# A change to a kernel

A Trainium2 kernel in raw Bass. Each change is traced through the code before it is run; then its result is given, and at the end why.

## The inputs

From the reference program:

~~~python
kernel_name = 'mk_gnn_ffn_d4_gnn_r32_2f7deb'
~~~

The reference program's inputs, by name, type and shape:

~~~text
x: float32 [625, 256]
src: int32 [10000]
dst: int32 [10000]
edge_type_2: int32 [10000]
L0_gnn_W_l: float32 [256, 256]
L0_gnn_W_r: float32 [256, 256]
L0_gnn_b_r: float32 [256]
L0_ffn_ln1_w: float32 [256]
L0_ffn_ln2_w: float32 [256]
L0_ffn_wq: float32 [256, 256]
L0_ffn_wk: float32 [128, 256]
L0_ffn_wv: float32 [128, 256]
L0_ffn_wo: float32 [256, 256]
L0_ffn_router_w: float32 [8, 256]
L0_ffn_w1: float32 [8, 682, 256]
L0_ffn_w2: float32 [8, 256, 682]
L0_ffn_w3: float32 [8, 682, 256]
L1_gnn_W_rel: float32 [2, 256, 256]
L1_gnn_b_rel: float32 [2, 256]
L1_gnn_W_ih: float32 [1024, 256]
L1_gnn_b_ih: float32 [1024]
L1_gnn_b_hh: float32 [1024]
L1_gnn_W1: float32 [128, 256]
L1_gnn_b1: float32 [128]
L1_gnn_W2: float32 [128, 128]
L1_gnn_b2: float32 [128]
L1_gnn_W3: float32 [256, 128]
L1_gnn_b3: float32 [256]
L1_ffn_gamma: float32 [256]
L1_ffn_beta: float32 [256]
L1_ffn_Wr: float32 [256, 8]
L1_ffn_br: float32 [8]
L1_ffn_W1: float32 [8, 256, 512]
L1_ffn_b1: float32 [8, 512]
L1_ffn_W2: float32 [8, 512, 256]
L1_ffn_b2: float32 [8, 256]
L2_gnn_W_u: float32 [8, 256]
L2_gnn_b_u: float32 [8]
L2_gnn_W_v: float32 [8, 256]
L2_ffn_router_w: float32 [8, 256]
L2_ffn_w1: float32 [8, 256, 256]
L2_ffn_b1: float32 [8, 256]
L2_ffn_w2: float32 [8, 256, 256]
L2_ffn_b2: float32 [8, 256]
L3_gnn_dWl1: float32 [3, 256, 256]
L3_gnn_dWr1: float32 [3, 256, 256]
L3_gnn_db1: float32 [3, 256]
L3_gnn_dWl2: float32 [3, 256, 256]
L3_gnn_dWr2: float32 [3, 256, 256]
L3_gnn_db2: float32 [3, 256]
L3_gnn_pool_w: float32 [3, 256]
L3_gnn_uWl1: float32 [2, 256, 256]
L3_gnn_uWr1: float32 [2, 256, 256]
L3_gnn_ub1: float32 [2, 256]
L3_gnn_uWl2: float32 [2, 256, 256]
L3_gnn_uWr2: float32 [2, 256, 256]
L3_gnn_ub2: float32 [2, 256]
L3_ffn_W1: float32 [256, 1024]
L3_ffn_b1: float32 [1024]
L3_ffn_Wg: float32 [1024, 8]
L3_ffn_bg: float32 [8]
L3_ffn_Wd: float32 [8, 1024, 256]
L3_ffn_bd: float32 [8, 256]
~~~

## The kernel

This version passes the check below. Parts that the changes do not touch are left out, as marked.

~~~python
from contextlib import ExitStack
import numpy as np
import concourse.bass as bass
from concourse import mybir
F32 = mybir.dt.float32
BF16 = mybir.dt.bfloat16
F16 = mybir.dt.float16
I32 = mybir.dt.int32
ALU = mybir.AluOpType
ACT = mybir.ActivationFunctionType
AX = mybir.AxisListType
N = 625
D = 256
E = 10000
TP = 125
NT = N // TP
KD = D // 128
NX = 8
HID0 = 682
M0 = -(-HID0 // 128)
FULL0 = HID0 // 128 * 128
REST0 = HID0 - FULL0
SPLIT = 64
TAIL0 = SPLIT + REST0
ET = E // TP
GE = 2
NG = ET // GE
HALVES = ((0, 375), (375, 250))
HALF_TILES = ((0, 3), (3, 5))
LEVELS = (625, 313, 157, 79)
SLOTS = 128
PICKS = {0: 2, 1: 2, 3: 1}
BLOCKS = {L: NX + (k * N - NX) // SLOTS for L, k in PICKS.items()}
MOST = max(BLOCKS.values())
WIDE0 = KD * (2 * FULL0 + TAIL0)
HID1 = 512
M1 = HID1 // 128
# ... lines 38 to 47 stand in the diff
def rounds(L, i):
    b = i % AHEAD[L]
    earlier = sum(len(range(b, BLOCKS[M], AHEAD[M])) for M in PICKS if M < L and b < AHEAD[M])
    return 16 * (earlier + i // AHEAD[L] + 1)
def loads(L, i):
    b = i % BUFFERS[L]
    earlier = sum(len(range(b, BLOCKS[M], BUFFERS[M])) for M in BUFFERS if M < L and b < BUFFERS[M])
    return 16 * (earlier + i // BUFFERS[L] + 1)
NEG = -1.0e30
def tiles(n):
    return [(t, t * TP, min(TP, n - t * TP)) for t in range(-(-n // TP))]
class Fields:
    def __init__(self, *fields):
        self.at, self.size = {}, 0
        for name, width in fields:
            self.at[name] = (self.size, width)
            self.size += width
    def __call__(self, tensor, name, parts=128):
        a, w = self.at[name]
        return tensor[0:parts, a:a + w]
CONST = Fields(("ident", 128), ("ones", 128), ("iota", 626), ("cos", NT * 64), ("sin", NT * 64),
               ("causal", TP), ("before", TP), ("before8", 64), ("groups", 2 * NG), ("cummean", 3 * 313))
ROWS = Fields(("l0_b_r", D), ("l1_b_rel", 2 * D), ("l1_b3", D))
ROWS3 = Fields(*[(f"l3_db{k}_{i}", D) for i in range(3) for k in (1, 2)],
              *[(f"l3_ub{k}_{i}", D) for i in range(2) for k in (1, 2)])
COLS = Fields(("ln1_w", KD), ("ln2_w", KD), ("b_rel", 2 * KD), ("b_ih", 6), ("b_hh", 6), ("g_b1", 1), ("g_b2", 1),
              ("gamma", KD), ("beta", KD), ("l3_b1", 8), ("b_u", 1), ("l1_br", 1), ("l3_bg", 1))
W0 = Fields(("wl", KD * D), ("wr", KD * D), ("wqkv", KD * 512), ("wo", KD * D), ("router", KD * NX))
W1 = Fields(("w_rel", 2 * KD * D), ("w_ih", KD * 768), ("w1", KD * 128), ("w2", 128), ("w3", D))
# ... lines 77 to 80 left out
def build(nc, io, out):
    with ExitStack() as ctx:
        def sb(name, shape, dt=F32):
            return ctx.enter_context(nc.sbuf_tensor(name, shape, dt))
        def sem(name):
            return ctx.enter_context(nc.semaphore(name))
# ... lines 87 to 96 left out
        XN = sb("XN", [TP, NT, D])
# ... lines 98 to 102 left out
        MB = sb("MB", [128, NT * N])
# ... lines 104 to 116 left out
            sem(x) for x in ("patterns_out", "patterns_ready", "groups_in", "tables_in"))
        src_in, dst_in, means_ready, var_taken, root_added, rms_ready = (
            sem(x) for x in ("src_in", "dst_in", "means_ready", "var_taken", "root_added", "rms_ready"))
        power = sb("power", [TP, NT])
        scratch = sb("scratch", [TP, 2 * NT * NX * NX])
        power_set, cell_in, tanh_in, tanh_in_read, tanh_out = (
            sem(x) for x in ("power_set", "cell_in", "tanh_in", "tanh_in_read", "tanh_out"))
        A0T = arena[0:TP, 0:NT * N].rearrange("p (t n) -> p t n", t=NT)
        A1T = arena[0:TP, NT * N:2 * NT * N].rearrange("p (t n) -> p t n", t=NT)
        AR = (A0T, A1T)
        PS = ctx.enter_context(nc.psum_tensor("PS", [128, 8, 512], F32))
        PF = PS[:, :, :].rearrange("p b n -> p (b n)")
        ident = CONST(const, "ident")
        ones = CONST(const, "ones")
        def wv(tensor, fields, name, k):
            return fields(tensor, name).rearrange("p (k n) -> p k n", k=k)
        const_in, w0_in, x_in, type_in, small_in, gnn3_in, w1_3_in = (
            sem(n) for n in ("const_in", "w0_in", "x_in", "type_in", "small_in", "gnn3_in", "w1_3_in"))
        slot_in = [sem(f"slot_in{b}") for b in range(2)]
        out_done = sem("out_done")
        act_full, act_free = sem("act_full"), sem("act_free")
        dve_full, dve_free = sem("dve_full"), sem("dve_free")
        chain = sem("chain")
        onehots, edge_mm = ([sem(f"{x}{d}") for d in range(NT)] for x in ("onehots", "edge_mm"))
        adj_full, adj_copied, adj_copied_act = sem("adj_full"), sem("adj_copied"), sem("adj_copied_act")
        assert GE * NG == ET
        var_ready, rstd_ready = sem("var_ready"), sem("rstd_ready")
        xn_ready = sem("xn_ready")
# ... lines 145 to 150 stand in the diff
        hid_full, hid_free, y_full, y_used = ({L: sem(f"{x}{L}") for L in (2,)}
                                              for x in ("hid_full", "hid_free", "y_full", "y_used"))
        silu_ready = sem("silu_ready")
        bsum_ready, gates_ready, cell_tanh, cell_ready = (
            sem(x) for x in ("bsum_ready", "gates_ready", "cell_tanh", "cell_ready"))
        wuv_ready, u_full, u_out, shift_ready, gat_exp, larger_ready, gat_tr, gat_pt = (
            sem(x) for x in ("wuv_ready", "u_full", "u_out", "shift_ready", "gat_exp", "larger_ready", "gat_tr",
                             "gat_pt"))
        gat_out, gat_sums, gat_turned, gat_y, gat_taken = (
            sem(x) for x in ("gat_out", "gat_sums", "gat_turned", "gat_y", "gat_taken"))
        u_in = [sem(f"u_in{b}") for b in range(2)]
        pattern_ready, numbered = sem("pattern_ready"), sem("numbered")
        chosen_ready, slots_ready, rows_ready, spill_ready, flat_out = (
            sem(x) for x in ("chosen_ready", "slots_ready", "rows_ready", "spill_ready", "flat_out"))
        xs_full, xs_taken, ys_full, ys_taken = ({L: sem(f"{x}{L}") for L in PICKS}
                                                for x in ("xs_full", "xs_taken", "ys_full", "ys_taken"))
        xs_in, ys_out = ([sem(f"{x}{b}") for b in range(max(AHEAD.values()))] for x in ("xs_in", "ys_out"))
        mixed_in = [sem(f"mixed_in{t}") for t in range(NT)]
        pair_full, pair_taken = sem("pair_full"), sem("pair_taken")
        wide_in, narrow_in = ([sem(f"{x}{b}") for b in range(2)] for x in ("wide_in", "narrow_in"))
        expert_in = [sem(f"expert_in{b}") for b in range(max(BUFFERS.values()))]
        left_taken, gnn3_used = sem("left_taken"), sem("gnn3_used")
        act1_full, act1_taken = sem("act1_full"), sem("act1_taken")
        router_in = sem("router_in")
        skip_ready, msg_ready = sem("skip_ready"), sem("msg_ready")
        rows_in, x_biased, skip_biased = sem("rows_in"), sem("x_biased"), sem("skip_biased")
        proj_full, proj_taken, inv_ready, scaled_ready = (
            sem(x) for x in ("proj_full", "proj_taken", "inv_ready", "scaled_ready"))
# ... lines 179 to 216 left out
        vv = view(MB, NT * 384, TP, NT, 128)
# ... lines 218 to 237 left out
        XL = {1: view(MB, 0, TP, 3, D), 2: view(MB, 768, TP, 2, D), 3: view(MB, 1280, TP, 1, D)}
# ... lines 239 to 306 left out
        hidden_turned = {}
# ... lines 308 to 326 left out
        def _(pe):
# ... lines 328 to 333 left out
            def dve_bank():
                if n["v"] >= 4:
                    pe.wait_ge(dve_free, n["v"] - 3)
                n["v"] += 1
                return 4 + (n["v"] - 1) % 4
            def emptied():
                pe.wait_ge(act_free, n["a"])
                pe.wait_ge(dve_free, n["v"])
            def stay_busy(bank, times):
                for _ in range(times):
                    pe.matmul(PS[:, bank, 0:128], ident, ident, start=True, stop=True)
            def transposes(src, rows_=N, wait=True, busy=0):
                ts = tiles(rows_)
                for part in (ts[:4], ts[4:]):
# ... lines 348 to 350 left out
                    if part[0][0] == 0:
                        stay_busy(banks[0], busy)
                    for t, c0, c in part:
# ... lines 354 to 356 left out
                        mm = [pe.transpose(PS[:, banks[k], c0 - part[0][1]:c0 - part[0][1] + c],
                                           src[0:c, t, k * 128:(k + 1) * 128], ident[0:c, 0:c]) for k in range(KD)]
# ... lines 359 to 475 left out
                    base = 3 * (d % 2)
                    def edge_tile(q):
                        for m in range(NT):
                            mm = pe.matmul(PS[0:TP, base + m // 2, m % 2 * 2 * TP:(m % 2 + 1) * 2 * TP],
                                           src_hot[d % 2][:, q, m * TP:(m + 1) * TP], dst_hot[d % 2][:, q, :],
                                           start=False, stop=False)
                        mm.then_inc(edge_mm[d], 1)
                    if d >= 2:
                        pe.wait_ge(adj_copied_act, d - 1)
                    if d == 0:
                        pe.wait_ge(zeros_ready, 1)
                    for b in range(3):
                        pe.matmul(PS[0:TP, base + b, 4 * TP:512], zeros[:, 0:TP], zeros[:, 0:512 - 4 * TP], start=True, stop=False)
                    for q in range(2):
                        pe.wait_ge(onehots[d], q + 1)
                        edge_tile(q)
                    with pe.Fori(0, more, 2) as i:
                        for q in range(4):
                            pe.wait_ge(onehots[d], 2 * i + (q + 3))
                            edge_tile((q + 2) % 4)
                    for b in range(3):
                        mm = pe.matmul(PS[0:TP, base + b, 4 * TP:512], zeros[:, 0:TP], zeros[:, 0:512 - 4 * TP], start=False, stop=True)
                    mm.then_inc(adj_full, 1)
                    if d + 1 < NT:
                        more = further(d + 1)
                    beside(d)
                pe.wait_ge(act_free, n["a"])
            def layer0_attention():
# ... lines 504 to 509 stand in the diff
                        mm = pe.matmul(PS[0:c, bank, :], XT[:, k, c0:c0 + c], wqkv[:, k, :],
                                       start=(k == 0), stop=(k == KD - 1))
# ... lines 512 to 524 stand in the diff
                def scores(s):
                    t, g, j = STEPS[s]
                    keys, at = (t + 1) * TP, score_at_step(s)
                    if s >= 2:
                        pe.wait_ge(probs_ready, needs_room(s) + 1)
                    for c0, c1 in ((0, min(keys, 512)), (512, keys)):
                        if c1 > c0:
                            mm = pe.matmul(PF[0:TP, at + c0:at + c1],
                                           qkT[64 * g:64 * g + 64, j, t * TP:(t + 1) * TP],
                                           qkT[64 * g:64 * g + 64, 2, c0:c1], start=True, stop=True)
                    mm.then_inc(scores_full, 1)
                def turn(s):
                    t, g, j = STEPS[s]
# ... lines 538 to 544 stand in the diff
                        if kb == 4:
                            pe.wait_ge(pt_copied, s)
                        mm = pe.transpose(PS[0:TP, bank, at:at + TP], probs[s % 4][:, kb * TP:(kb + 1) * TP],
                                          ident[0:TP, 0:TP])
                    mm.then_inc(pt_full, 1)
                def output(m):
                    t, g, j = STEPS[2 * m]
                    if m:
                        pe.wait_ge(y_taken, m)
                    if m == pairs - 1:
                        stay_busy(6, 3)
                    pe.wait_ge(pt_copied, 2 * m + 2)
                    for kb in range(t + 1):
                        mm = pe.matmul(PS[0:64, 6, 0:2 * TP], vv[:, kb, 64 * g:64 * g + 64],
                                       pT[m % 2][:, kb, :], start=(kb == 0), stop=(kb == t))
                    mm.then_inc(y_out_full, 1)
                def project(m):
                    t, k_ = STEPS[2 * m][0], LAST.index(m)
                    if k_:
                        pe.wait_ge(proj_taken, k_)
                    if k_ == NT - 1:
                        stay_busy(7, 4)
                    pe.wait_ge(y_taken, m + 1)
                    for k in range(KD):
                        mm = pe.matmul(PS[0:TP, 7, 0:D], XT[:, k, t * TP:(t + 1) * TP], wo[:, k, :],
                                       start=(k == 0), stop=(k == KD - 1))
# ... lines 571 to 585 stand in the diff
                stay_busy(bank, {0: 13, 1: 9, 3: 0}[L])
                pe.wait_ge(pattern_ready, 3)
                pe.wait_ge(chosen_ready, NTH[L] + 1)
                pe.matmul(PS[0:TP, bank, 0:(NT + 1) * NX], upper, chosen.rearrange("p t e -> p (t e)"),
                          start=True, stop=False)
                for t in range(NT):
                    later = NT - t
                    mm = pe.matmul(PS[0:TP, bank, (t + 1) * NX:(NT + 1) * NX].rearrange("p (t e) -> p t e", e=NX), ones16,
                                   chosen[:, t, :].unsqueeze(1).broadcast_to([TP, later, NX]),
                                   start=False, stop=(t == NT - 1))
                mm.then_inc(dve_full, 1)
            def slot_table(L):
                pairs = PICKS[L] * NT
                pe.wait_ge(dve_free, n["v"])
                bank = dve_bank()
                stay_busy(bank, {0: 20, 1: 20, 3: 15}[L])
                pe.wait_ge(slots_ready, NTH[L] + 1)
                for a in range(pairs):
                    mm = pe.matmul(PS[:, bank, 0:2 * BLOCKS[L]], in_slot(L)[:, a, :], values(L)[:, a, :],
                                   start=(a == 0), stop=(a == pairs - 1))
                mm.then_inc(dve_full, 1)
            def turn_rows(L, i):
                depth = AHEAD[L]
                pe.wait_ge(xs_in[i % depth], rounds(L, i))
                if i:
                    pe.wait_ge(xs_taken[L], i)
                for k in range(KD):
                    mm = pe.transpose(PS[:, 7, k * 128:(k + 1) * 128], xs_rows[L][:, i % depth, k * 128:(k + 1) * 128],
                                      ident)
                mm.then_inc(xs_full[L], 1)
            def layer0_moe():
# ... lines 617 to 622 left out
                def up(i):
# ... lines 624 to 630 left out
                    for bank, ms in enumerate(((0, 1), (2, 3), (4,))):
# ... lines 632 to 653 left out
                stay_busy(7, 16)
# ... lines 655 to 663 left out
            def moe(L, blocks, floats1):
                hid = HT[:, 0:blocks * N].rearrange("p (m n) -> p m n", m=blocks)
                per = 2 * blocks
                with pe.Fori(0, NX // 2) as i:
                    for b in range(2):
# ... lines 669 to 671 left out
                        for half, (c0, c) in enumerate(HALVES):
# ... lines 673 to 683 left out
            def feature_major(w, kk, m_blocks, src, m0=0):
                for m in range(m0, m0 + m_blocks):
                    for c0, c in HALVES:
                        bank = act_bank()
                        for k in range(kk):
                            mm = pe.matmul(PS[:, bank, 0:c], w[:, k, m * 128:(m + 1) * 128], src[:, k, c0:c0 + c],
                                           start=(k == 0), stop=(k == kk - 1))
                        mm.then_inc(act_full, 1)
            def layer1_gnn():
# ... lines 693 to 714 left out
                pe.wait_ge(dve_free, n["v"])
                stay_busy(4 + n["v"] % 4, 10)
# ... lines 717 to 727 left out
            def layer1_moe():
# ... lines 729 to 755 left out
                stay_busy(7, 15)
# ... lines 757 to 767 left out
            def layer2_gnn():
# ... lines 769 to 784 left out
                hidden_turned["uv"] = n["a"]
# ... lines 786 to 799 left out
                stay_busy(4, 10)
# ... lines 801 to 847 left out
            def layer3_gnn():
                pe.wait_ge(gnn3_in, 96)
                for i in range(3):
# ... lines 851 to 863 left out
                    pe.wait_ge(dve_free, n["v"])
                    stay_busy(4, (2, 4, 13)[i])
# ... lines 866 to 876 left out
                    for t, c0, c in ts:
                        if t == 0:
                            stay_busy(4, (2, 2, 6)[i])
# ... lines 880 to 908 left out
                src, small = XL[3], LEVELS[3]
                for i in (1, 0):
# ... lines 911 to 921 left out
                    def combine(wl, wr_, other):
                        for t, c0, c in ts:
                            bank = dve_bank()
                            parts = [(other, wr_)] + [(CMT, wl)] * (c0 < small)
                            for j, (src_, w) in enumerate(parts):
# ... lines 927 to 932 left out
                    running_mean(src, small)
# ... lines 934 to 944 left out
                    src, small = XN, rows_
                pe.sem_inc(gnn3_used, 1)
            def layer3_moe():
# ... lines 948 to 955 left out
                def turn_hidden(t):
# ... lines 957 to 962 left out
                    hidden_turned[t] = n["a"]
# ... lines 964 to 990 left out
                stay_busy(0, 32)
# ... lines 992 to 1011 left out
        def _(dve):
            n = {"v": 0, "chain": 0, "norm": 0}
            def link(ins):
                n["chain"] += 1
                ins.then_inc(chain, 1)
                dve.wait_ge(chain, n["chain"])
            def taken(ins):
                ins.then_inc(dve_free, 1)
# ... lines 1020 to 1023 left out
            def own_banks():
                dve.wait_ge(dve_free, n["v"])
# ... lines 1026 to 1032 left out
            def add_and_measure():
                for t in range(NT + 1):
                    if t < NT:
                        b = bank()
                        taken(dve.tensor_tensor(X[:, t, :], X[:, t, :], PS[0:TP, b, 0:D], ALU.add))
                    if t:
                        dve.wait_ge(dve_free, n["v"] - (t < NT))
                        ins = dve.bn_stats(stats[:, t - 1, :], X[:, t - 1, :])
                link(ins)
            def layer_norm(src, dst, signal, measured=False, times=1.0, plus=1e-5):
                mv = col[:, 64:64 + NT * 2].rearrange("p (t s) -> p t s", t=NT)
                if not measured:
                    for t in range(NT):
                        ins = dve.bn_stats(stats[:, t, :], src[:, t, 0:D])
# ... lines 1047 to 1051 left out
                for t in range(NT):
                    ins = dve.tensor_scalar(dst[:, t, 0:D], src[:, t, 0:D], mv[:, t, 0:1], col[:, 8 + t:9 + t],
# ... lines 1054 to 1081 left out
            def take_transposes(dst, rows_=N, scale=None, bias=None):
                ts = tiles(rows_)
                for part in (ts[:4], ts[4:]):
# ... lines 1085 to 1088 left out
                    if scale is None:
                        taken(dve.tensor_copy(dst[:, 0, c0:c1], PS[:, b, 0:c1 - c0]))
                    elif bias is None:
                        taken(dve.tensor_scalar(dst[:, 0, c0:c1], PS[:, b, 0:c1 - c0], scale[:, 0:1], None, ALU.mult))
                    else:
                        taken(dve.tensor_scalar(dst[:, 0, c0:c1], PS[:, b, 0:c1 - c0], scale[:, 0:1], bias[:, 0:1],
                                                ALU.mult, ALU.add))
            def take_projected(rows_):
                for t, c0, c in tiles(rows_):
                    b = bank()
                    taken(dve.tensor_copy(XWE[0:c, t, 0:D], PS[0:c, b, 0:D]))
            def take_root(rows_, bias):
                for t, c0, c in tiles(rows_):
                    b = bank()
                    taken(dve.tensor_tensor(ROOT[0:c, t, :], PS[0:c, b, 0:D], ROWS3(rows3, bias, TP)[0:c, :],
                                            ALU.add))
                own_banks()
            def sage(rows_, level, first, finish):
                ts = tiles(rows_)
                rd = 80 + 8 * level
                for t, c0, c in ts:
# ... lines 1110 to 1115 left out
                    taken(ins)
                    own_banks()
# ... lines 1118 to 1128 left out
            def gating(L):
# ... lines 1130 to 1134 left out
                taken(dve.tensor_copy(lg, PS[0:TP, b, 0:NT * NX].rearrange("p (t e) -> p t e", t=NT)))
                own_banks()
# ... lines 1137 to 1185 left out
            def routing(L):
# ... lines 1187 to 1195 left out
                if L == 1:
                    dve.wait_ge(router_in, 16)
                    taken(dve.tensor_tensor(lg, logit, l1_br.unsqueeze(1).broadcast_to([TP, NT, NX]), ALU.add))
                else:
                    taken(dve.tensor_copy(lg, logit))
                own_banks()
# ... lines 1202 to 1222 left out
                taken(dve.tensor_copy(order, PS[0:TP, b, 0:(NT + 1) * NX].rearrange("p (t e) -> p t e", e=NX)))
                own_banks()
# ... lines 1225 to 1240 left out
                for c, v in enumerate((place, blk)):
# ... lines 1242 to 1262 left out
                taken(dve.tensor_copy(table[:, 0:2 * blocks], PS[:, b, 0:2 * blocks]))
                own_banks()
# ... lines 1265 to 1304 left out
            def edges():
# ... lines 1306 to 1330 left out
                ins.then_inc(dve_free, 7)
                dve.wait_ge(dve_free, 7)
# ... lines 1333 to 1384 left out
                cut = slice((NT - 1) * TP, N)
                dve.tensor_copy(AB[:, :, 2:4, cut], PS[0:TP, 1, 0:4 * TP].rearrange("p (m r c) -> p r m c", m=2, r=2))
                dve.tensor_copy(AB[:, :, 4, cut], PS[0:TP, 2, 0:2 * TP].rearrange("p (r c) -> p r c", r=2)
                                ).then_inc(adj_copied, 1)
                dve.wait_ge(adj_copied, 1)
                both_types(NT - 1)
                finish_taken(NT - 3)
                finish_taken(NT - 2)
                dve.memset(ahead_mask[:, 0:N - TP], 0.0)
                dve.wait_ge(tables_in, 32)
                dve.tensor_copy(ahead_mask[:, N - TP:N], CONST(const, "causal", TP))
                b = bank()
                dve.wait_ge(act_free, 18)
                ins = finish(NT - 1, PS[0:TP, b, 0:D + 1])
                taken(ins)
                own_banks()
            def layer0_attention():
                layer_and_rms_norm()
                take_transposes(XT, scale=COLS(cols, "ln1_w"))
                residual_norm()
                cos = CONST(const, "cos", TP).rearrange("p (t n) -> p t n", t=NT)
                sin = CONST(const, "sin", TP).rearrange("p (t n) -> p t n", t=NT)
                for t in range(NT):
                    b = bank()
                    src = PS[0:TP, b, 0:384].rearrange("p (h n) -> p h n", h=6)
                    r0 = rope[:, 0, :].rearrange("p (h n) -> p h n", h=6)
                    r1 = rope[:, 1, :].rearrange("p (h n) -> p h n", h=6)
                    def per_head(v, n0, n1):
# ... lines 1413 to 1422 stand in the diff
                                          PS[:, b, 0:375].rearrange("p (k n) -> p k n", k=3)))
                mx, nmx, rsum, rinv = (col[:, 160 + 4 * k:164 + 4 * k] for k in range(4))
                def row_max(s):
                    t, g, j = STEPS[s]
                    r, keys, at = s % 4, (t + 1) * TP, score_at_step(s)
                    dve.wait_ge(scores_full, s + 1)
                    score = PF[0:TP, at:at + keys]
                    link(dve.tensor_tensor_reduce(score, score, ahead_mask[:, N - keys:N], 1.0, -3.0e38, ALU.add, ALU.max,
                                                  mx[:, r:r + 1]))
                    if s >= 4:
                        dve.wait_ge(probs_ready, s - 3)
                    dve.tensor_scalar(nmx[:, r:r + 1], mx[:, r:r + 1], -0.125, None, ALU.mult).then_inc(nmax_ready, 1)
                def invert(s):
                    r = s % 4
                    dve.wait_ge(probs_ready, s + 1)
                    if s >= 4:
                        dve.wait_ge(scaled_ready, s - 3)
                    dve.reciprocal(rinv[:, r:r + 1], rsum[:, r:r + 1]).then_inc(inv_ready, 1)
                def take_turned(s):
                    t, g, j = STEPS[s]
                    m, near = s // 2, min(t + 1, 4)
                    dve.wait_ge(pt_full, s + 1)
                    if m >= 2:
                        dve.wait_ge(y_out_full, m - 1)
                    ins = dve.tensor_copy(pT[m % 2][:, 0:near, j * TP:(j + 1) * TP], turned(4 + j)[:, 0:near, :])
                    if t == 4:
                        ins = dve.tensor_copy(pT[m % 2][:, 4, j * TP:(j + 1) * TP], PS[0:TP, 7, j * 128:j * 128 + TP])
                    ins.then_inc(pt_copied, 1)
                def take_projected_rows(m):
                    t, k = STEPS[2 * m][0], LAST.index(m)
                    dve.wait_ge(proj_full, k + 1)
                    dve.tensor_tensor(XN[:, t, :], XN[:, t, :], PS[0:TP, 7, 0:D], ALU.add).then_inc(proj_taken, 1)
                    dve.wait_ge(proj_taken, k + 1)
                    dve.tensor_tensor_reduce(ROOT[:, t, :], XN[:, t, :], XN[:, t, :], 1.0, 0.0, ALU.mult,
                                             ALU.add, col[:, 24 + t:25 + t]).then_inc(chain, 1)
                    n["chain"] += 1
# ... lines 1459 to 1465 stand in the diff
                        if k < len(STEPS):
# ... lines 1467 to 1474 stand in the diff
                n["chain"] += 1
                take_transposes(XT, scale=COLS(cols, "ln2_w"))
                dve.memset(chosen[:, NT, :], 0.0)
                for b in range(2):
                    dve.memset(gated[b][:, M0 - 1, :], 0.0)
                routing(0)
                dve.wait_ge(xs_full[0], 1)
                take_rows(0, 0)
                for i in range(BLOCKS[0]):
                    if i >= 2:
                        dve.wait_ge(ys_full[0], i - 1)
                    for bank, ms in enumerate(((0, 1), (2, 3), (4,))):
                        if i == 0 and bank == 2:
                            dve.wait_ge(xs_full[0], 2)
                            take_rows(0, 1)
                        dve.wait_ge(silu_ready, 3 * i + bank + 1)
                        w, m = len(ms) * SLOTS, ms[0]
                        ins = dve.tensor_tensor(gated[i % 2][:, m:m + len(ms), :], swish[:, m:m + len(ms), :],
                                                PS[:, bank, w:2 * w].rearrange("p (m n) -> p m n", n=SLOTS), ALU.mult)
                        if bank == 2:
                            ins = dve.tensor_tensor(gated[i % 2][SPLIT:TAIL0, M0 - 1, :], swish[SPLIT:TAIL0, M0 - 1, :],
                                                    PS[SPLIT:TAIL0, bank, 2 * w:2 * w + SLOTS], ALU.mult)
                        ins.then_inc(pair_taken, 1)
                    if 0 < i < BLOCKS[0] - 1:
                        dve.wait_ge(xs_full[0], i + 2)
                        dve.wait_ge(pair_full, 3 * i)
                        take_rows(0, i + 1)
                mix_rows(0)
            def layer1_gnn():
# ... lines 1504 to 1507 left out
                for r in range(2):
                    for t in range(NT):
                        b = bank()
                        taken(dve.tensor_tensor(msg[r][:, t, 0:D], PS[0:TP, b, 0:D],
                                                ROWS(rows, "l1_b_rel", TP)[:, r * D:(r + 1) * D], ALU.add))
                        own_banks()
# ... lines 1514 to 1523 left out
            def layer1_moe():
# ... lines 1525 to 1542 left out
                for t in range(NT):
                    b = bank()
                    taken(dve.tensor_tensor(X[:, t, :], X[:, t, :], PS[0:TP, b, 0:D], ALU.add))
                own_banks()
                mix_rows(1)
            def layer2_gnn():
# ... lines 1549 to 1603 left out
                taken(dve.tensor_copy(vcol, PS[0:TP, b, 0:NT * 40].rearrange("p (t e) -> p t e", t=NT)[:, :, 32:40]))
                own_banks()
# ... lines 1606 to 1661 left out
            def layer3_gnn():
# ... lines 1663 to 1710 left out
                for i in (1, 0):
                    ts = tiles(LEVELS[i])
                    for t, c0, c in ts:
                        skip = SKIP[i][0:c, t, :]
                        if c0 < LEVELS[3 if i else 1]:
                            b = bank()
                            taken(dve.tensor_tensor(skip, PS[0:c, b, 0:D], skip, ALU.add))
                            own_banks()
                        dve.tensor_scalar(ROOT[0:c, t, :], skip, 0.0, None, ALU.max).then_inc(xn_ready, 1)
                    take_transposes(ST, LEVELS[i])
                    if i:
                        for t, c0, c in ts:
                            b = bank()
                            taken(dve.tensor_tensor(XN[0:c, t, :], PS[0:c, b, 0:D],
# ... lines 1725 to 1729 left out
            def layer3_moe():
# ... lines 1731 to 1747 left out
                for t in range(NT):
                    b = bank()
                    taken(dve.tensor_tensor(X[:, t, :], X[:, t, :], PS[0:TP, b, 0:D], ALU.add))
                own_banks()
# ... lines 1752 to 1765 left out
        def _(act):
# ... lines 1767 to 1783 left out
            def take_projected(rows_):
                for t, c0, c in tiles(rows_):
                    b = bank()
                    act.activation(XWE[0:c, t, 0:D], PS[0:c, b, 0:D], ACT.Copy).then_inc(act_free, 1)
# ... lines 1788 to 1800 left out
            def edges():
                total, neg_mean, squares, shift = (col[:, a:a + NT] for a in (24, 32, 40, 48))
                act.wait_ge(patterns_out, 1)
                act.activation(iota16, numbers[:, 0:626], ACT.Copy).then_inc(patterns_ready, 1)
                act.wait_ge(patterns_out, 2)
                act.activation(target16.rearrange("p d c -> p (d c)"), numbers[:, 626:626 + 2 * NT * TP], ACT.Copy
                               ).then_inc(patterns_ready, 1)
                act.wait_ge(x_in, 32)
                for t in range(NT):
                    ins = act.activation(XN[:, t, :], X[:, t, :], ACT.Copy, accum_out=total[:, t:t + 1])
                ins.then_inc(means_ready, 1)
                act.wait_ge(means_ready, 1)
                act.activation(neg_mean, total, ACT.Copy, scale=-1.0 / D).then_inc(means_ready, 1)
# ... lines 1814 to 1822 left out
                def take(dst, src):
                    b = n["a"]
                    n["a"] += 1
                    act.wait_ge(act_full, n["a"])
                    act.activation(dst, PS[0:dst.shape[0], 7 - b % 2, 0:src], ACT.Copy).then_inc(act_free, 1)
                def adjacency(d):
                    cut = slice(d * TP, (d + 1) * TP)
                    base = 3 * (d % 2)
                    act.wait_ge(adj_full, d + 1)
                    for b in range(2 if d < NT - 1 else 1):
                        ins = act.activation(AB[:, :, 2 * b:2 * b + 2, cut],
                                             PS[0:TP, base + b, 0:4 * TP].rearrange("p (m r c) -> p r m c", m=2, r=2),
                                             ACT.Copy)
                    if d < NT - 1:
                        ins = act.activation(AB[:, :, 4, cut], PS[0:TP, base + 2, 0:2 * TP].rearrange("p (r c) -> p r c", r=2),
                                             ACT.Copy)
                    ins.then_inc(adj_copied_act, 1)
                for d in range(NT):
                    adjacency(d)
                    if d == 0:
                        for k in range(KD):
                            take(XT[:, k, 0:4 * TP], 4 * TP)
                        for k in range(KD):
                            take(XT[:, k, 4 * TP:N], TP)
                    if d == 1:
                        for t in range(NT):
                            take(XWE[:, t, 0:D], D)
                    for t in {1: (0, 1), 2: (2, 3, 4)}.get(d, ()):
                        take(ROOT[:, t, :], D)
                    if d:
# ... lines 1853 to 1858 stand in the diff
                    r, keys, at = s % 4, (t + 1) * TP, score_at_step(s)
                    act.wait_ge(nmax_ready, s + 1)
                    if s >= 4:
                        act.wait_ge(pt_full, s - 3)
                    act.activation(probs[r][:, 0:keys], PF[0:TP, at:at + keys], ACT.Exp,
                                   bias=nmx[:, r:r + 1], scale=0.125, accum_out=rsum[:, r:r + 1]).then_inc(probs_ready, 1)
                def normalise(s):
                    t, g, j = STEPS[s]
                    r, keys = s % 4, (t + 1) * TP
                    act.wait_ge(inv_ready, s + 1)
                    act.activation(probs[r][:, 0:keys], probs[r][:, 0:keys], ACT.Identity,
                                   scale=rinv[:, r:r + 1]).then_inc(scaled_ready, 1)
                def take_output(m):
                    t, g, j = STEPS[2 * m]
                    act.wait_ge(y_out_full, m + 1)
                    for j in range(2):
                        ins = act.activation(XT[64 * j:64 * j + 64, g, t * TP:(t + 1) * TP],
                                             PS[0:64, 6, j * TP:(j + 1) * TP], ACT.Copy)
                    ins.then_inc(y_taken, 1)
                weigh(0)
# ... lines 1879 to 1892 stand in the diff
                for i in range(BLOCKS[0] + 1):
                    if i < BLOCKS[0]:
                        for bank, ms in enumerate(((0, 1), (2, 3), (4,))):
                            act.wait_ge(pair_full, 3 * i + bank + 1)
                            w, m = len(ms) * SLOTS, ms[0]
                            if i:
                                act.wait_ge(pair_taken, 3 * (i - 1) + bank + 1)
                            ins = act.activation(swish[:, m:m + len(ms), :],
                                                 PS[:, bank, 0:w].rearrange("p (m n) -> p m n", n=SLOTS), ACT.Silu)
                            if bank == 2:
                                ins = act.activation(swish[SPLIT:TAIL0, M0 - 1, :], PS[0:REST0, bank, 2 * w:2 * w + SLOTS],
                                                     ACT.Silu)
                            ins.then_inc(silu_ready, 1)
                    if i:
                        act.wait_ge(ys_full[0], i)
                        b = (i - 1) % AHEAD[0]
                        if i > AHEAD[0]:
                            act.wait_ge(ys_out[b], rounds(0, i - 1 - AHEAD[0]))
                        act.activation(ys[0][:, b, :], PS[:, 5 + (i - 1) % 2, 0:D],
                                       ACT.Copy).then_inc(ys_taken[0], 1)
            def layer1_gnn():
                take_transposes(XT)
                act.wait_ge(bsum_ready, 1)
                for r in range(2):
                    feature_major(KD, ACT.Relu, lambda m: ST[:, m, :],
                                  lambda m: COLS(cols, "b_rel")[:, r * KD + m:r * KD + m + 1])
                feature_major(KD, ACT.Identity, lambda m: ST[:, m, :], lambda m: 0.0)
                for m in range(6):
# ... lines 1921 to 1931 left out
            def hidden(L, blocks, at):
                hid = HT[:, 0:blocks * N].rearrange("p (m n) -> p m n", m=blocks)
                act.sem_inc(hid_free[L], 4)
                with act.Fori(0, NX // 2) as i:
                    for b in range(2):
                        for half, (c0, c) in enumerate(HALVES):
# ... lines 1938 to 1942 left out
            def turn_comb():
                for c0, c in ((0, 500), (500, 125)):
                    b = bank()
                    act.activation(combT[:, c0:c0 + c], PS[0:NX, b, 0:c], ACT.Copy).then_inc(act_free, 1)
# ... lines 1947 to 1959 left out
            def layer2_gnn():
# ... lines 1961 to 1982 left out
                def take_sums(h, part):
# ... lines 1984 to 1987 left out
                    act.activation(sums_t[:, h % 2, c0:c0 + c], PS[0:33, bank, 0:c], ACT.Copy).then_inc(gat_sums, 1)
                def take_y(h):
                    act.wait_ge(gat_turned, h + 1)
                    act.activation(heads_y[:, h * NT:(h + 1) * NT, :],
                                   PS[0:TP, h % 2, 128:128 + NT * 33].rearrange("p (t c) -> p t c", t=NT),
                                   ACT.Copy).then_inc(gat_y, 1)
# ... lines 1994 to 2009 left out
            def layer3_gnn():
                load_table(ACT.Exp)
                for i in range(3):
# ... lines 2013 to 2026 left out
                    if i < 2:
                        for t, c0, c in tiles(rows_):
                            b = bank()
                            act.activation(SKIP[i][0:c, t, :], PS[0:c, b, 0:D], ACT.Copy).then_inc(act_free, 1)
                            act.wait_ge(act_free, n["a"])
                            act.sem_inc(skip_ready, 1)
                        for t, c0, c in tiles(rows_):
                            b = bank()
                            act.activation(BM[0:c, t, 0:kept], PS[0:c, b, 0:kept], ACT.Copy).then_inc(act_free, 1)
                        for kt, k0, kc in tiles(kept):
                            b = bank()
                            act.activation(ADJ[i + 1][0:kc, kt, :], PS[0:kc, b, 0:kept],
                                           ACT.Copy).then_inc(act_free, 1)
                small = LEVELS[3]
                for i in (1, 0):
                    for which in range(2):
                        for k in range(KD):
                            b = bank()
                            act.activation(CMT[:, k, 0:small], PS[:, b, 0:small], ACT.Copy).then_inc(act_free, 1)
# ... lines 2046 to 2048 left out
            def layer3_moe():
# ... lines 2050 to 2054 left out
                def take_hidden(t):
                    for half in range(2):
                        b = bank()
                        act.activation(hidden_rows[t][:, half * 512:(half + 1) * 512], PS[0:TP, b, :],
                                       ACT.Copy).then_inc(act_free, 1)
# ... lines 2060 to 2062 left out
                for i in range(BLOCKS[3]):
# ... lines 2064 to 2066 left out
                    act.activation(xs[3][i % 2][:, 0:4, :], PS[:, 2 * (i % 2), :].rearrange("p (m n) -> p m n", m=4),
                                   ACT.Copy).then_inc(left_taken, 1)
# ... lines 2069 to 2102 left out
            pool.tensor_tensor(upper, CONST(const, "before", TP), ident[0:TP, 0:TP], ALU.add).then_inc(pattern_ready, 1)
# ... lines 2104 to 2169 left out
        def _(sp):
            def in_rows(dst, src, signal):
                for p0, p1 in ((0, 120), (120, TP)):
                    sp.dma_start(dst[p0:p1], src[p0:p1]).then_inc(signal, 16)
# ... lines 2174 to 2178 left out
            in_rows(nodes[:, 0, :], io["src"], src_in)
# ... lines 2180 to 2200 left out
            def experts(L, size):
# ... lines 2202 to 2207 left out
                sp.wait_ge(act_free, hidden_turned["uv"])
                sp.dma_start(u_rows, uvT[0:NX, :]).then_inc(u_out, 16)
                sp.wait_ge(u_out, 16)
                for b, (h0, h1) in enumerate(((1, 3), (3, NX))):
# ... lines 2212 to 2291 left out
            for t in range(NT):
                sp.wait_ge(act_free, hidden_turned[t])
# ... lines 2294 to 2309 left out
def constants():
# ... lines 2311 to 2324 left out
    put("sin", (np.sin(emb) * sign).reshape(NT, TP, 64).transpose(1, 0, 2))
# ... lines 2326 to 2336 left out
def kernel(**inputs):
# ... lines 2338 to 2359 left out
    for j, name in enumerate(("L2_gnn_b_u", "L1_ffn_br", "L3_ffn_bg")):
        per_expert[0:NX, j] = a[name]
    pre = "L3_gnn_"
    host = {
        "const": constants(),
        **{name: np.ascontiguousarray(a[key].reshape(ET, TP).T)
           for name, key in (("src", "src"), ("dst", "dst"), ("etype", "edge_type_2"))},
# ... lines 2367 to 2398 left out
~~~

## The check

Each version is built for the chip and then run in the instruction-level simulator with its race detector on. The run must end, and the outputs must be finite and agree with the reference within bounds. A version can fail by a data race, a semaphore race, a deadlock, NaN or inf, wrong values, a read of memory that it has not written, or a refusal by the build. The simulator fills memory that was never written with NaN and refuses most reads of bytes that still belong to an earlier tile.

## Change 1, to the kernel above

~~~diff
--- before.py
+++ after.py
@@ -38,10 +38,10 @@
 SIZE1 = KD * HID1 + M1 * D + M1
 M3 = 8
 HID3 = M3 * 128
-STEPS = [(t, g, j) for t in range(NT - 1, -1, -1) for g in range(2) for j in range(2)]
-LAST = [max(s for s, (u, g, j) in enumerate(STEPS) if u == t) // 2 for t in range(NT - 1, -1, -1)]
+STEPS = [(t, g, j) for t, g in ((4, 0), (4, 1), (3, 0), (0, 0), (3, 1), (0, 1), (2, 0), (1, 0), (2, 1), (1, 1)) for j in range(2)]
+LAST = [max(s for s, (u, g, j) in enumerate(STEPS) if u == t) // 2 for t in (4, 3, 0, 2, 1)]
 OPENED = [[s + 2] if s < 2 else [2 * s, 2 * s + 1] if s < 4 else [s + 4] for s in range(len(STEPS) - 4)]
-OPENED += [[] for s in range(7)]
+OPENED += [[] for s in range(9)]
 AHEAD = {0: 4, 1: 4, 3: 4}
 BUFFERS = {1: 7, 3: 9}
 NTH = {L: j for j, L in enumerate(PICKS)}
@@ -145,6 +145,7 @@
         gnn_weights_used = sem("gnn_weights_used")
         layer_done = sem("layer_done")
         zeros_ready, at_ready, rope_ready = sem("zeros_ready"), sem("at_ready"), sem("rope_ready")
+        rotated = sem("rotated")
         scores_full, nmax_ready, probs_ready = sem("scores_full"), sem("nmax_ready"), sem("probs_ready")
         pt_full, pt_copied, y_out_full, y_taken = (sem(x) for x in ("pt_full", "pt_copied", "y_out_full", "y_taken"))
         logit_ready, exp_ready, comb_ready = sem("logit_ready"), sem("exp_ready"), sem("comb_ready")
@@ -504,6 +505,7 @@
                 transposes(ROOT, busy=18)
                 emptied()
                 wqkv = wv(w0, W0, "wqkv", KD)
+                hidden_turned["qkv"] = n["v"]
                 for t, c0, c in tiles(N):
                     bank = dve_bank()
                     for k in range(KD):
@@ -512,13 +514,14 @@
                     mm.then_inc(dve_full, 1)
                 for t, c0, c in tiles(N):
                     bank = dve_bank()
-                    if t == 4:
-                        stay_busy(bank, 5)
+                    if t >= 3:
+                        stay_busy(bank, (9, 9)[t - 3])
                     pe.wait_ge(rope_ready, t + 1)
                     for k in range(3):
                         mm = pe.transpose(PS[:, bank, k * TP:(k + 1) * TP], qk[:, t, k * 128:(k + 1) * 128],
                                           ident[0:TP, 0:TP])
                     mm.then_inc(dve_full, 1)
+                stay_busy(0, 5)
                 emptied()
                 wo = wv(w0, W0, "wo", KD)
                 pairs = len(STEPS) // 2
@@ -538,7 +541,7 @@
                     if s >= 2:
                         pe.wait_ge(pt_copied, s - 1)
                     if s == 0:
-                        stay_busy(4, 12)
+                        stay_busy(4, 10)
                     pe.wait_ge(scaled_ready, s + 1)
                     for kb in range(t + 1):
                         bank, at = (4 + j, kb * 128) if kb < 4 else (7, j * 128)
@@ -571,15 +574,15 @@
                     mm.then_inc(proj_full, 1)
                 scores(0)
                 scores(1)
-                for s in range(len(STEPS) + 2):
+                for s in range(len(STEPS) + 4):
                     for opened in OPENED[s]:
                         scores(opened)
                     if s < len(STEPS):
                         turn(s)
+                    if s % 2 == 0 and s // 2 - 2 in LAST:
+                        project(s // 2 - 2)
                     if s % 2 == 0 and 2 <= s <= 2 * pairs:
                         output(s // 2 - 1)
-                    if s % 2 and (s - 3) // 2 in LAST:
-                        project((s - 3) // 2)
                 pe.wait_ge(proj_taken, NT)
             def places(L):
                 bank = dve_bank()
@@ -1413,10 +1416,11 @@
                         return v[:, t, n0:n1].unsqueeze(1).broadcast_to([TP, 6, n1 - n0])
                     dve.tensor_tensor(r0, src, per_head(cos, 0, 64), ALU.mult)
                     dve.tensor_tensor(r1[:, :, 0:32], src[:, :, 32:64], per_head(sin, 0, 32), ALU.mult)
-                    link(dve.tensor_tensor(r1[:, :, 32:64], src[:, :, 0:32], per_head(sin, 32, 64), ALU.mult))
-                    taken(dve.tensor_copy(vv[:, t, :], PS[0:TP, b, 384:512]))
+                    dve.tensor_tensor(r1[:, :, 32:64], src[:, :, 0:32], per_head(sin, 32, 64), ALU.mult).then_inc(rotated, 1)
+                    dve.wait_ge(rotated, t + 1)
                     link(dve.tensor_tensor(qk[:, t, :], rope[:, 0, :], rope[:, 1, :], ALU.add))
                     dve.sem_inc(rope_ready, 1)
+                own_banks()
                 for t in range(NT):
                     b = bank()
                     taken(dve.tensor_copy(qkT[:, :, t * TP:(t + 1) * TP],
@@ -1459,7 +1463,7 @@
                 row_max(0)
                 row_max(1)
                 invert(0)
-                for s in range(len(STEPS) + 3):
+                for s in range(len(STEPS) + 4):
                     for opened in OPENED[s]:
                         row_max(opened)
                     for k in (range(s + 1, s + 2) if s < 3 else range(4, 6) if s == 3 else range(s + 2, s + 3)):
@@ -1467,8 +1471,9 @@
                             invert(k)
                     if s < len(STEPS):
                         take_turned(s)
-                    if s % 2 == 0 and (s - 4) // 2 in LAST:
-                        take_projected_rows((s - 4) // 2)
+                    if s % 2 == 1 and (s - 5) // 2 in LAST[:-1]:
+                        take_projected_rows((s - 5) // 2)
+                take_projected_rows(LAST[-1])
             def layer0_moe():
                 rms_norm()
                 dve.tensor_tensor(X[:, :, :], X[:, :, :], XN[:, :, :], ALU.add).then_inc(chain, 1)
@@ -1853,6 +1858,10 @@
                         take(sums[:, d - 1, :], D + 1)
             def layer0_attention():
                 take_transposes(XT, scale=COLS(cols, "ln1_w"))
+                for t in range(NT):
+                    act.wait_ge(rotated, t + 1)
+                    act.activation(vv[:, t, :], PS[0:TP, 4 + (hidden_turned["qkv"] + t) % 4, 384:512], ACT.Copy
+                                   ).then_inc(dve_free, 1)
                 nmx, rsum, rinv = (col[:, 164 + 4 * k:168 + 4 * k] for k in range(3))
                 def weigh(s):
                     t, g, j = STEPS[s]
@@ -1879,14 +1888,14 @@
                 weigh(1)
                 normalise(0)
                 for s in range(len(STEPS) + 2):
+                    if s % 2 and s >= 3:
+                        take_output((s - 3) // 2)
                     ready = [s + 1] if s < 3 else [4, 5] if s == 3 else [s + 2]
                     for j in range(2):
                         if j < len(OPENED[s]):
                             weigh(OPENED[s][j])
                         if j < len(ready) and ready[j] < len(STEPS):
                             normalise(ready[j])
-                    if s % 2 and s >= 3:
-                        take_output((s - 3) // 2)
             def layer0_moe():
                 take_transposes(XT, scale=COLS(cols, "ln2_w"))
                 gating(0)
~~~

### Trace

1. The hunks, in order.
- STEPS and LAST: the pair order becomes m0..m9 = (4,0),(4,1),(3,0),(0,0),(3,1),(0,1),(2,0),(1,0),(2,1),(1,1). OPENED gets 9 empty tails.
- A new semaphore `rotated`.
- PE: `hidden_turned["qkv"] = n["v"]` is recorded before the qkv tiles.
- PE: `stay_busy` goes on the dve bank for t = 3 and 4, and on bank 0 before `emptied()`.
- PE: 10 instead of 12 warm-up matmuls on bank 4.
- PE loop: 24 trips, with project(m) at s = 2m+4 ahead of output(m+1).
- DVE: the vv copy is removed, `rotated` replaces a chain link, and `own_banks()` is added.
- DVE loop: 24 trips, with projected rows taken at s = 2m+5 and the last one after the loop.
- ACT: copies vv from banks 4 to 7 and increments `dve_free`.
- ACT loop: take_output moves ahead of weigh and normalise.

2. Tables. STEPS still has 20 entries and j = s % 2. For t = 4,3,0,2,1 the last pairs are 1,4,5,8,9, so LAST = [1,4,5,8,9], which is ascending. OPENED is 16 + 9 = 25 long. PE and DVE index up to 23 and ACT up to 21, so no index overruns. Opened steps are 2, 3, (4,5), (6,7), then 8..19 at s = 4..15, and each step is opened exactly once after steps 0 and 1.

3. Do the score banks still fit? Steps 0..3 are still t = 4 with 625 keys, and all later ones have at most 500 keys, as before. `score_at_step` and `needs_room` are left out. The split between two-bank and one-bank steps is unchanged at every s, but a dependence on exact t cannot be excluded from the printed lines. The mask slice `ahead_mask[:, N - keys:N]` follows t from STEPS and needs no order between blocks.

4. The ACT bank for vv. `dve_bank` returns 4 + (old n) % 4. With n0 the recorded value, tile t is in bank 4 + (n0+t) % 4, exactly the ACT expression. The PE body precedes the act body in the text, and the sp body already reads `hidden_turned` the same way, so the key exists. The operands are legal: ScalarE reads fp32 from PSUM on 125 partitions and writes SBUF.

5. Can ACT and DVE meet in one bank, which the Trainium skill's PSUM page calls a collision even for two reads? DVE reads the bank in three tensor_tensor ops, and the third carries `.then_inc(rotated, 1)`. ACT waits `rotated, t + 1`. The DVE queue is strict FIFO and the two earlier reads are ahead of the third. DVE then moves to the next bank. The last tile, t = 4, shares a bank with tile 0. PE writes it only after `dve_free >= n0+1`, which is ACT's first copy, itself after DVE's reads. Both readers are clear.

6. The rope buffers. The add into qk reads r0 and r1 after `dve.wait_ge(rotated, t + 1)`, so the same-engine read-after-write has its semaphore. The following trip rewrites rope after the add's link has been waited on. `rotated` has one incrementing engine and runs 1..5.

7. `dve_free` now has two incrementing engines. Can a wait be met by the wrong ones? PE's `emptied()` before the qkv tiles waits for n0, so the earlier increments have landed. ACT then adds n0+1..n0+5. DVE adds nothing until `own_banks()` has waited for n0+5, so its qkT copies give n0+6..n0+10. PE's transposes wait n0+2..n0+6. For t = 3 that is n0+5, and for t = 4 it is n0+6, the first qkT copy. Each value has one possible producer.

8. Who orders vv? The readers are the matmuls in output(m), behind `emptied()` at `dve_free >= n0+10`, which includes all five ACT copies. Writes over older MB contents: ACT waits for `rotated`, which DVE increments after everything it had waited for and completed, so ACT inherits the old writer's ordering. The old DVE copy of tile t came just after the same op. Views next to vv in MB are left out, but qk, vv and rope were all live together before.

9. Added matmuls. `stay_busy(bank, 9)` follows dve_bank's wait on the previous user. `stay_busy(0, 5)` writes bank 0 while DVE is reading banks 4 to 7. The ACT users of banks 0 to 3 were drained by the first `emptied()`, and scores(0) follows on PE. The warm-up values are overwritten by matmuls with start=True or by transposes.

10. PE project by hand: m = 1,4,5,8,9 fall at s = 6,12,14,20,22. At s = 6, `y_taken >= 2` implies output(1), which waited `pt_copied >= 4`, so DVE has finished with bank 7's t = 4 transposes. Later projects wait for proj_taken 1,2,3,4. For m = 4, t = 3: pairs 2 and 4 filled both g halves of XT, and `y_taken >= 5` covers them. For m = 5, t = 0: pairs 3 and 5, count 6. Pairs 6,8 (t = 2) and 7,9 (t = 1) are covered by 9 and 10. The other XT blocks written meanwhile are disjoint.

11. DVE taking by hand: s = 7,13,15,21 for m = 1,4,5,8, then 9 after the loop. The indices k are 0..4, matching proj_full 1..5. The tightest place is PE s = 14, where project(5) needs proj_taken 2 from DVE s = 13. DVE there needs scores_full 18 (PE s = 13), probs_ready 16 (ACT trip 13 weighs 17 and step 15 went at trip 11), pt_full 14 (PE s = 13), y_out_full 5 (PE s = 10) and proj_full 2 (PE s = 12). All are earlier. At the end, project(9) at s = 22 needs proj_taken 4 from DVE s = 21, which needs PE s = 20. That closes as well.

12. Does ACT's earlier take_output make a cycle? At trip s = 2m+3 it needs output(m) on PE trip 2m+2. That needs pt_copied 2m+2 from DVE trip 2m+1, and turn(2m+2) needs scaled_ready 2m+3. ACT had normalised step 2m+4 by trip 2m+2. scores(2m+6) needs an earlier probs, already weighed. First trip: take_output(0) at s = 3 follows weigh(4), weigh(5) and normalise(3). PE trip 2 needs scaled_ready 3 and `pt_copied >= 2`, both available. Trip 15: output(6) needs y_taken 6, given at trip 13, and the project(5) shown in step 11. Trip 21 takes output(9), issued at PE s = 20 after project(8), whose proj_taken 3 comes from DVE s = 15. No cycle appears.

13. Reuse of probs and pT. weigh(s) waits `pt_full, s - 3`, and take_turned(s) waits `y_out_full, m - 1`, so the slot of pair m-2 is read out. For t = 0, near = 1 and output reads kb = 0 only, so no stale block enters. Chain counts stay relative: one link fewer on each rope trip, with n["chain"] never advanced for it. `own_banks()` cannot starve, since ACT's vv loop needs only `rotated`.

14. Weighing. No fault follows from the printed lines. The riskiest new access is ACT's read of the qkv bank and write of vv, closed by `act.wait_ge(rotated, t + 1)` on one side and by `own_banks()` plus `emptied()` on the other. The remaining doubt lies in the unseen score_at_step and needs_room and in the total semaphore count. The forecast is a pass.

Verdict before the run: it passes the check (chance of passing: 84 in 100).

### Result

The version passed the check. It also gave the right result on a Trainium2 chip.

## Why change 1 passed

A near version failed with a semaphore race:

~~~text
SemaphoreRace: DVE (I-5164) increments semaphore 131:dve_free from 15 to 16 and is not ordered after PE (I-582)'s wait for it >= 13, which can be met by Activation (I-7305) (incremented it to 13) and also by this update: on hardware the wait may pass after either.
~~~

From that version to this one:

~~~diff
--- before.py
+++ after.py
@@ -1421,4 +1421,5 @@
                     link(dve.tensor_tensor(qk[:, t, :], rope[:, 0, :], rope[:, 1, :], ALU.add))
                     dve.sem_inc(rope_ready, 1)
+                own_banks()
                 for t in range(NT):
                     b = bank()
~~~

The place most easily broken is `dve_free`, which this change makes two engines raise during the rope phase. ACT's five vv copies each add one, and so do DVE's five qkT copies. With n0 the value when the qkv tiles begin, PE's `dve_bank` waits before transposes 0 to 4 are for n0+2 to n0+6.

The added `own_banks()`, through `dve.wait_ge(dve_free, n["v"])`, makes DVE wait for n0+5 before its first qkT copy. ACT alone can then produce n0+1 to n0+5, and DVE n0+6 to n0+10.

The near version lacks that line. DVE's first qkT copy needs only transpose 0, which needs n0+2, so it could land before ACT's third copy. The message shows this: PE's wait for 13 was met by Activation, yet DVE's update from 15 to 16 is not ordered after it. With n0 likely 10, 13 is the wait before transpose 1, whose bank is that of qkv tile 2. If passed early, the transpose could overwrite columns 0 to 374 while DVE's or ACT's reads of the bank are unfinished. DVE's reads are in fact finished by then, since its early update comes after all five rope trips (`rope_ready >= 2` alone would not cover tile 2); ACT's read of columns 384 to 511 need not be, so the exposure is a PE write and an ACT read in one bank, a collision by the Trainium skill's PSUM page (not run on a chip).

The deciding rule, that an update ordered neither after a wait nor after the increments the wait counted may not also meet it, comes from the message.

The trace in hindsight. The forecast was right, and step 7 decided it: it splits the `dve_free` values between ACT and DVE at `own_banks()`, the very line whose absence made the near version fail. Steps 5 and 8 apply the same counts to the banks and to vv correctly.

Step 12 has one false general claim: "ACT had normalised step 2m+4 by trip 2m+2". For m = 0, trip 2 normalises step 3, and step 4 comes in trip 3. turn(2) needs only scaled_ready 3, so the conclusion stands.

Step 3 rested on the left-out `score_at_step` and `needs_room`. The pass settles that doubt, and the doubt about the semaphore total, for this version.

To carry over. When part of one engine's work moves to another while both raise the same counting semaphore, check for each wait that every increment it does not count is ordered after the wait or after the increments it counts.
